# A change to a kernel

A Trainium2 kernel in Tile for eight cores. Each change is traced through the code before it is run; then its result is given, and at the end why.

## The inputs

From the reference program:

~~~python
kernel_name = 'mk_perceiver_d1_seqx_r4_761e1c'
~~~

The reference program's inputs, by name, type and shape, before any split over the cores:

~~~text
x: bfloat16 [2, 256, 256]
ctx_1024: bfloat16 [2, 4096, 256]
L0_xattn_w_q: bfloat16 [256, 256]
L0_xattn_w_kv: bfloat16 [256, 32]
L0_xattn_w_concat: bfloat16 [256, 256]
L0_attn_W_qkv: bfloat16 [256, 3072]
L0_attn_b_qkv: bfloat16 [3072]
L0_attn_W_out: bfloat16 [1024, 256]
L0_attn_b_out: bfloat16 [256]
L0_ffn_gate_w: bfloat16 [16, 256]
L0_ffn_gate_bias: bfloat16 [16]
L0_ffn_Wg: bfloat16 [16, 128, 256]
L0_ffn_Wu: bfloat16 [16, 128, 256]
L0_ffn_Wd: bfloat16 [16, 256, 128]
L0_ffn_Ws_g: bfloat16 [256, 256]
L0_ffn_Ws_u: bfloat16 [256, 256]
L0_ffn_Ws_d: bfloat16 [256, 256]
~~~

## The kernel

This version passes the check below. Parts that the changes do not touch are left out, as marked.

~~~python
import concourse.bass as bass
import concourse.tile as tile
from concourse import mybir
from concourse.masks import make_identity
BF = mybir.dt.bfloat16
F32 = mybir.dt.float32
ACT = mybir.ActivationFunctionType
ALU = mybir.AluOpType
AX = mybir.AxisListType
ET = mybir.EngineType
ALL = [list(range(8))]
R8 = ("core_a", "core_b", "hbm")
R4 = ("core_b", "hbm")
def input_shard_spec():
    return {
        "x": ("core_a", R4, None),
        "ctx_1024": ("core_a", R4, None),
        "L0_ffn_Wg": (R8, None, None),
        "L0_ffn_Wu": (R8, None, None),
        "L0_ffn_Wd": (R8, None, None),
        "L0_ffn_Ws_g": (R8, None),
        "L0_ffn_Ws_u": (R8, None),
        "L0_ffn_Ws_d": (R8, None),
    }
VW = 17
WG, WU, WD, WSG, WSU, WSD, WTOT = 0, 512, 1024, 1536, 1600, 1664, 1728
def kernel(tc, ins, outs):
    nc = tc.nc
    V, S, G, T, SP = nc.vector, nc.scalar, nc.gpsimd, nc.tensor, nc.sync
    mm = T.matmul
# ... lines 31 to 35 left out
    ):
        tiles = {}
        def tl(shape, dt, name):
            if name not in tiles:
                tiles[name] = cp.tile(shape, dt, name=name)
            return tiles[name]
        def bk(bank, name, dt=F32, n=1):
            return pp.tile([128, (512 if dt == F32 else 1024) * n], dt, offset=2048 * bank, name=name)
        x_in = tl([64, 256], BF, "x_in")
# ... lines 45 to 49 left out
        S.dma_start(out=ctx[:, 0:2, :], in_=csrc[:, 0:2, :])
        SP.dma_start(out=wkv[:], in_=ins["L0_xattn_w_kv"].rearrange("(c p) n -> p c n", p=128))
        S.dma_start(out=ctx[:, 2:4, :], in_=csrc[:, 2:4, :])
# ... lines 53 to 65 left out
        wc = tl([128, 2, 256], BF, "wc")
        wout = tl([128, 8, 256], BF, "wout")
        def kw(par, J):
            return (J // 2) * 4 + par * 2 + J % 2
        def late_loads():
            SP.dma_start(out=wqkv[:, :, 1024:2048], in_=wqs[:, :, 1024:2048])
            for hf in range(2):
                SP.dma_start(out=wc[64 * hf:64 * hf + 64], in_=ins["L0_xattn_w_concat"][128 * hf:128 * hf + 128].rearrange("(t p) n -> p t n", t=2))
            for s_ in range(2):
                for a_ in range(2):
                    SP.dma_start(out=wout[64 * s_:64 * s_ + 64, 4 * a_:4 * a_ + 4, :], in_=ins["L0_attn_W_out"].rearrange("(m s a d) n -> s a d m n", s=2, a=2, d=64)[s_, a_])
            SP.dma_start(out=wqkv[:, :, 0:1024], in_=wqs[:, :, 0:1024])
            SP.dma_start(out=wqkv[:, :, 2048:3072], in_=wqs[:, :, 2048:3072])
        bq = tl([128, 8], BF, "bq")
        bv = tl([128, 8], BF, "bv")
        bo = tl([1, 256], BF, "bo")
# ... lines 82 to 95 left out
        ident = tl([128, 128], BF, "ident")
# ... lines 97 to 100 left out
        G.affine_select(out=mask[:], in_=mask[:], compare_op=ALU.is_ge, fill=0.0, base=0, pattern=[[-16, 4]], channel_multiplier=1)
        G.affine_select(out=mask[:], in_=mask[:], compare_op=ALU.is_ge, fill=0.0, base=15, pattern=[[16, 4]], channel_multiplier=-1)
        pay = tl([128, 1024 + 8 * VW], BF, "pay")
        PA = 256 + 8 * VW
# ... lines 105 to 109 left out
        def kcol(ch):
            return ch * 128 if ch < 2 else PA + (ch - 2) * 128
        pv = pay[:, 256:PA].rearrange("p (c v) -> p c v", v=VW)
        G.memset(pv[:, :, 16:17], 1.0)
        onesm = tl([128, 128], BF, "onesm")
        G.memset(onesm[:], 1.0 / 256)
        ones1 = tl([1, 64], BF, "ones1")
# ... lines 117 to 131 left out
        g8 = tl([64, 8], F32, "g8")
        G.memset(g8[:], -1e30)
        def pe_warm(dst, n):
            for _ in range(n):
                mm(dst, lhsT=zer[:, 0:128], rhs=zer[:, 0:dst.shape[-1]], start=True, stop=True, skip_group_check=True)
# ... lines 137 to 145 left out
        G.tensor_tensor(out=rs[:], in0=ve[:], in1=mhalf[0:64, 0:1], op=ALU.pow)
# ... lines 147 to 150 left out
        ctxT = tl([128, 2, 1024], BF, "ctxT")
        def ctx_T(p, eng, bank):
            ps = bk(bank, f"cps{p}", BF)
            for k in range(2):
                for c in range(2):
                    T.transpose(ps[:, (c * 2 + k) * 128:(c * 2 + k + 1) * 128], ctx[:, 2 * p + k, c * 128:(c + 1) * 128], ident[:])
            eng(ctxT[:, :, p * 256:(p + 1) * 256], ps[:, 0:512].rearrange("p (c k) -> p c k", c=2))
        def ctx_K(p, eng, bank):
            ps = bk(bank, f"kps{p}")
            for c in range(2):
                mm(ps[0:64, 0:256], lhsT=wk8[:, c].rearrange("p a b -> p (a b)"), rhs=ctxT[:, c, p * 256:(p + 1) * 256], start=(c == 0), stop=(c == 1))
            eng(pay[0:64, kcol(2 * p):kcol(2 * p) + 256], ps[0:64, 0:256])
        vps_ = [None]
        def ctx_V(p):
            for ch in (2 * p, 2 * p + 1):
                for c in range(2):
                    mm(vps_[0][:, ch * 16:(ch + 1) * 16], lhsT=ctxT[:, c, ch * 128:(ch + 1) * 128], rhs=wkv[:, c, 16:32], start=(ch == 0 and c == 0), stop=(c == 1), skip_group_check=True)
        ctx_T(0, S.copy, 0)
        pe_warm(wz[:, 0:256], 1)
        ctx_T(1, S.copy, 1)
        tps = bk(5, "tps1", BF)
        for c in range(2):
            T.transpose(tps[:, c * 64:(c + 1) * 64], xn[:, c * 128:(c + 1) * 128], ident[0:64, 0:64])
        xnT = tl([128, 2, 64], BF, "xnT")
        V.tensor_copy(xnT[:].rearrange("p c f -> p (c f)"), tps[:, 0:128])
        pe_warm(wz[:, 0:256], 1)
        qps = bk(6, "qps")
        for ht in range(4):
# ... lines 179 to 181 left out
        for hf in range(2):
            V.tensor_tensor(
                out=Qbd[0:64, hf],
                in0=qps[0:64, hf * 128:(hf + 1) * 128].rearrange("p (o q) -> p o q", o=1).to_broadcast([64, 4, 128]),
                in1=mask[:].rearrange("p (b o) -> p b o", o=1).to_broadcast([64, 4, 128]), op=ALU.mult,
            )
        ko = [tl([128, PA], BF, f"koa{j}") for j in range(3)], [tl([128, 768], BF, f"kob{j}") for j in range(3)]
# ... lines 189 to 192 left out
        NIT = 32
        def kt(i, n=128):
            s_, ch = order[i]
            return pay[0:n, kcol(ch):kcol(ch) + 128] if s_ == 0 else (ko[0][s_ - 1][0:n, ch * 128:(ch + 1) * 128] if ch < 2 else ko[1][s_ - 1][0:n, (ch - 2) * 128:(ch - 1) * 128])
        def vt(i):
            s_, ch = order[i]
            return pv[:, ch, :] if s_ == 0 else ko[0][s_ - 1][:, 256 + ch * VW:256 + (ch + 1) * VW]
        sps, Pt = {}, {}
        units = [[(0, 0), (1, 0)], [(0, 1), (1, 1)]] + [[(c, 0), (c, 1)] for c in range(2, NIT)]
        def do_S(i):
            if i >= NIT:
                pe_warm(bk(6, f"wz{i}"), 2 if i == NIT else 1)
                return
            sps[i] = bk(2 * (i % 2), f"sps{i}", F32, 2)
            for u, (c, hf) in enumerate(units[i]):
                mm(sps[i][:, u * 512:(u + 1) * 512], lhsT=kt(c), rhs=Qbd[:, hf].rearrange("p a b -> p (a b)"), start=True, stop=True)
        def do_exp(i):
            Pt[i] = wp.tile([128, 1024], BF, name=f"P{i}", tag="P", bufs=7)
            S.activation(Pt[i][:], sps[i][:], ACT.Exp, scale=0.25)
        def ops_floor():
            mm(ops_[0][:, 0:8 * VW], lhsT=onesb[:], rhs=tinyx[:].rearrange("p a b -> p (a b)"), start=True, stop=False, skip_group_check=True)
        def do_PV(i):
            for u, (c, hf) in enumerate(units[i]):
                for rb in range(4):
                    j = hf * 4 + rb
                    mm(
                        ops_[0][:, j * VW:(j + 1) * VW], lhsT=Pt[i][:, (u * 4 + rb) * 128:(u * 4 + rb + 1) * 128], rhs=vt(c),
                        start=False, stop=(i == NIT - 1), skip_group_check=True,
                    )
        ctx_K(1, S.copy, 5)
# ... lines 223 to 239 left out
        tb = [0]
        def pt(name, dt=BF):
            tb[0] ^= 1
            return bk(5 + tb[0], name, dt)
        bg = {}
        def at(i):
            def deco(f):
                bg.setdefault(i, []).append(f)
                return f
            return deco
        every_a = tl([128, 8, PA], BF, "every_a")
        every_b = tl([64, 8, 768], BF, "every_b")
        def gather(dst, src, nm):
            with tc.collective(replica_groups=ALL, shared_outs=[dst], sems=1) as cc:
                n = cc.remote_dma_broadcast_einops(dst, src, remote_sem=cc.sems[0], repeat="R p f -> S p R f")
                cc.wait_inc(cc.sems[0], n, acquire=[dst])
        slots = {}
        @at(0)
        def _():
            with tc.collective(replica_groups=ALL, shared_outs=[every_a[:], every_b[:]], sems=2) as cc:
                n = cc.remote_dma_broadcast_einops(every_a[:], pay[:, 0:PA], remote_sem=cc.sems[0], repeat="R p f -> S p R f")
                m = cc.remote_dma_broadcast_einops(every_b[:], pay[0:64, PA:], remote_sem=cc.sems[1], repeat="R p f -> S p R f")
                G.memset(wqkv[0:1, 0, 1024:1026], 0.0)
                cc.wait_inc(cc.sems[0], n, acquire=[every_a[:]])
                cc.wait_inc(cc.sems[1], m, acquire=[every_b[:]])
            late_loads()
        @at(1)
        def _():
            pid = V.partition_id()
            for j in range(3):
                slots[j] = V.snap((pid // 4) * 4 + (pid + (j + 1)) % 4)
            slots["b"] = V.snap((pid // 4) * 4)
        def take(j, b):
            ev = every_b if b else every_a
            V.tensor_copy((ko[1][j][0:64] if b else ko[0][j][:]).rearrange("p (o f) -> p o f", o=1), ev[:, bass.ds(slots[j], 1), :])
# ... lines 275 to 279 left out
        def wtr(m, off):
            ps = pt(f"wps{m}")
            for e in range(2):
                for c in range(2):
                    k = e * 2 + c
                    T.transpose(ps[:, k * 128:(k + 1) * 128], wnat[:, m, e, c * 128:(c + 1) * 128] if m < 2 else wdn[:, e, c, :], ident[:])
            V.tensor_copy(wt[:, off:off + 512], ps[:, 0:512])
        at(6)(lambda: wtr(0, WG))
# ... lines 288 to 291 left out
        def _():
            ps = pt("wps3")
            for n in range(3):
                for c in range(2):
                    k = n * 2 + c
                    T.transpose(ps[:, k * 32:(k + 1) * 32], wsn[:, n, c * 128:(c + 1) * 128], ident[0:32, 0:32])
            V.tensor_copy(wt[:, WSG:WSG + 192], ps[:, 0:192])
            gather(wall[:], wt[:], "w")
            for m, off in ((0, WSG), (1, WSU)):
                for c in range(2):
                    G.tensor_copy(wsT[:, m, c, :].rearrange("p (r f) -> p r f", r=8), wall[:, :, off + c * 32:off + c * 32 + 32])
        wkT = tl([128, 8, 256], BF, "wkT")
        def wk_tr(J):
            ps = pt(f"wk{J}")
            for jj in range(2):
                j = J * 2 + jj
                for c in range(2):
                    T.transpose(ps[:, (jj * 2 + c) * 128:(jj * 2 + c + 1) * 128], wqkv[:, c, 1024 + j * 128:1024 + (j + 1) * 128], ident[:])
            V.tensor_scalar(out=wkT[:, 2 * J:2 * J + 2, :].rearrange("p a b -> p (a b)"), in0=ps[:, 0:512], scalar1=0.125, scalar2=None, op0=ALU.mult)
        for J in range(4):
            at(21 + 2 * J)(lambda J=J: wk_tr(J))
# ... lines 313 to 321 left out
        def _():
            V.tensor_scalar(out=xc[:], in0=x_in[:], scalar1=mv[:, 0:1], scalar2=None, op0=ALU.subtract)
            V.tensor_copy(xch[:], xc[:])
            V.tensor_tensor(out=xcl[:], in0=xc[:], in1=xch[:], op=ALU.subtract)
        bqx = tl([128, 8, 64], BF, "bqx")
        at(15)(lambda: V.tensor_copy(bqx[:], bq[:].rearrange("p (j o) -> p j o", o=1).to_broadcast([128, 8, 64])))
        @at(16)
        def _():
            V.reduce_sum(out=wmean[:, 0:2], in_=wc[:], axis=AX.X)
            V.tensor_scalar(out=wmean[:, 0:2], in0=wmean[:, 0:2], scalar1=1.0 / 256, scalar2=None, op0=ALU.mult)
            for t in range(2):
                V.tensor_scalar(out=wcc[:, t], in0=wc[:, t], scalar1=wmean[:, t:t + 1], scalar2=None, op0=ALU.subtract)
        def wo_mean(k4):
            V.reduce_sum(out=wmean[:, 2 + k4 * 4:6 + k4 * 4], in_=wout[:, 4 * k4:4 * k4 + 4], axis=AX.X)
            V.tensor_scalar(out=wmean[:, 2 + k4 * 4:6 + k4 * 4], in0=wmean[:, 2 + k4 * 4:6 + k4 * 4], scalar1=1.0 / 256, scalar2=None, op0=ALU.mult)
            for k in range(4 * k4, 4 * k4 + 4):
                V.tensor_scalar(out=woutc[:, k], in0=wout[:, k], scalar1=wmean[:, 2 + k:3 + k], scalar2=None, op0=ALU.subtract)
        at(17)(lambda: wo_mean(0))
        at(19)(lambda: wo_mean(1))
        acc = [None]
        gwT = tl([128, 2, 16], F32, "gwT")
        gb5 = tl([64, 16], F32, "gb5")
# ... lines 344 to 347 left out
        def _():
            V.reduce_sum(out=bmean[:], in_=bo[:], axis=AX.X)
            V.tensor_scalar(out=bmean[:], in0=bmean[:], scalar1=1.0 / 256, scalar2=None, op0=ALU.mult)
            V.tensor_scalar(out=boc[:], in0=bo[:], scalar1=bmean[:], scalar2=None, op0=ALU.subtract)
            V.tensor_copy(ident32[:], ident[0:64, 0:64])
            V.reduce_sum(out=gm1[:], in_=gw[:], axis=AX.X)
            V.tensor_scalar(out=gm1[:], in0=gm1[:], scalar1=1.0 / 256, scalar2=None, op0=ALU.mult)
            V.tensor_scalar(out=gwc[:], in0=gw[:], scalar1=gm1[:], scalar2=None, op0=ALU.subtract)
        def acc_start():
            acc[0] = bk(7, "acc")
            a = acc[0]
            for c in range(2):
                mm(a[:, c * 64:(c + 1) * 64], lhsT=xch[:, c * 128:(c + 1) * 128], rhs=ident[0:64, 0:64], start=(c == 0), stop=False, skip_group_check=True)
            for c in range(2):
                mm(a[:, c * 64:(c + 1) * 64], lhsT=xcl[:, c * 128:(c + 1) * 128], rhs=ident[0:64, 0:64], start=False, stop=False, skip_group_check=True)
            mm(a[0:64, 128:384], lhsT=ident[0:64, 0:64], rhs=x_in[:], start=False, stop=False, skip_group_check=True)
        def const_c(ks):
            for k in ks:
                for c in range(2):
                    mm(acc[0][:, c * 64:(c + 1) * 64], lhsT=woutc[:, k, c * 128:(c + 1) * 128], rhs=bv[:, k:k + 1].to_broadcast([128, 64]), start=False, stop=False, skip_group_check=True)
        def const_r(ks):
            for k in ks:
                mm(acc[0][:, 128:384], lhsT=bv[:, k:k + 1].to_broadcast([128, 128]), rhs=wout[:, k, :], start=False, stop=False, skip_group_check=True)
        @at(14)
        def _():
            ps = pt("gwp", F32)
            for c in range(2):
                T.transpose(ps[:, c * 16:(c + 1) * 16], gwc[:, c * 128:(c + 1) * 128], ident32[0:16, 0:16])
            mm(ps[0:64, 32:48], lhsT=ones1[:], rhs=gb[:], start=True, stop=True, skip_group_check=True)
            V.tensor_scalar(out=gwT[:].rearrange("p a b -> p (a b)"), in0=ps[:, 0:32], scalar1=0.5, scalar2=None, op0=ALU.mult)
            V.scalar_tensor_tensor(out=gb5[:], in0=idx[:], scalar=-2.0 ** -22, in1=ps[0:64, 32:48], op0=ALU.mult, op1=ALU.add)
            V.tensor_scalar(out=gb5[:], in0=gb5[:], scalar1=0.5, scalar2=None, op0=ALU.add)
        x1ps_ = [None]
        def x1_start():
            x1ps_[0] = bk(5, "x1ps")
            for c in range(2):
                mm(x1ps_[0][:, c * 64:(c + 1) * 64], lhsT=xch[:, c * 128:(c + 1) * 128], rhs=ident[0:64, 0:64], start=(c == 0), stop=False, skip_group_check=True)
        epsr = tl([1, 64], F32, "epsr")
        one_f = tl([1, 64], F32, "one_f")
        G.memset(epsr[:], 256e-5)
        G.memset(one_f[:], 1.0)
        for i in range(NIT):
            if i > 1:
                do_exp(i)
                do_S(i + 2)
            if i == 3:
                ops_floor()
            for k in ((), (), (), (0, 1), (2, 3), (4, 5))[i] if i < 6 else (i,):
                do_PV(k)
            for f in bg.get(i, ()):
                f()
        x3 = tl([64, 256], BF, "x3")
        okall = tl([128, 8, 8], BF, "okall")
        flag = tl([128, 1], mybir.dt.int32, "flag")
        negones = tl([8, 128], BF, "negones")
        G.memset(negones[:], -1.0)
        def true_max(ssb, Ps):
            id32 = tl([128, 128], F32, "id32")
            V.tensor_copy(id32[:], ident[:])
            mx = tl([128, 8], F32, "mx")
            for b in range(8):
                ps = bk(4 + b % 2, f"tmx{b}")
                for kc_ in range(2):
                    T.transpose(ps[:, kc_ * 128:(kc_ + 1) * 128], ssb[:, kc_, b * 128:(b + 1) * 128], id32[:])
                V.tensor_reduce(out=mx[:, b:b + 1], in_=ps[:, 0:256], op=ALU.max, axis=AX.X)
            mB = bk(0, "mB", F32, 2)
            for b in range(8):
                mm(mB[:, b * 128:(b + 1) * 128], lhsT=mx[:, b:b + 1].to_broadcast([128, 128]), rhs=id32[:], start=True, stop=True)
            for kc_ in range(2):
                V.tensor_tensor(out=ssb[:, kc_, :], in0=ssb[:, kc_, :], in1=mB[:], op=ALU.subtract)
                S.activation(Ps[:, kc_, :], ssb[:, kc_, :], ACT.Exp)
        def slow_cross():
            segs = [(pay[0:64, 0:256], pay[0:64, PA:PA + 768])] + [(ko[0][j][0:64, 0:256], ko[1][j][0:64, :]) for j in range(3)]
            mx4 = tl([128, 8, 4], F32, "mx4")
            for j in range(8):
                hf, rb = divmod(j, 4)
                for g4 in range(4):
# ... lines 425 to 427 left out
                    for lo, r in ((0, sa), (256, sb[:, 0:256]), (512, sb[:, 256:768])):
                        mm(ps[:, lo:lo + r.shape[-1]], lhsT=qb, rhs=r, start=True, stop=True, skip_group_check=True)
                    V.tensor_reduce(out=mx4[:, j, g4:g4 + 1], in_=ps[:], op=ALU.max, axis=AX.X)
            mxb = tl([128, 8], BF, "mxb")
            V.tensor_reduce(out=mxb[:], in_=mx4[:], op=ALU.max, axis=AX.X)
            mtp = bk(6, "mtp", BF)
            T.transpose(mtp[0:8, 0:128], mxb[:], ident[:])
            mT = tl([8, 128], BF, "mT")
            V.tensor_copy(mT[:], mtp[0:8, 0:128])
            maug = tl([8, 8, 128], BF, "maug")
            V.tensor_tensor(out=maug[:], in0=mT[:].rearrange("p (o q) -> p o q", o=1).to_broadcast([8, 8, 128]), in1=ident[0:8, 0:8].rearrange("p (j o) -> p j o", o=1).to_broadcast([8, 8, 128]), op=ALU.mult)
            mflat = maug[:].rearrange("p a b -> p (a b)")
            ops_[0] = bk(4, "ops2")
            ops_floor()
            for i in range(NIT):
# ... lines 443 to 447 left out
                P = wp.tile([128, 1024], BF, name=f"PS{i}", tag="P", bufs=7)
                S.activation(P[:], ps[:], ACT.Exp, scale=0.25)
                for j in range(8):
                    mm(ops_[0][:, j * VW:(j + 1) * VW], lhsT=P[:, j * 128:(j + 1) * 128], rhs=vt(i), start=False, stop=(i == NIT - 1), skip_group_check=True)
        def warm(n):
            for _ in range(n):
                mm(acc[0][:, 450:512], lhsT=zer[:, 0:128], rhs=zer[:, 0:62], start=False, stop=False, skip_group_check=True)
        def tail(slow):
            x1_start()
            x1ps = x1ps_[0]
            acc_start()
            a = acc[0]
            o3 = ops_[0][:, 0:8 * VW].rearrange("p (j v) -> p j v", v=VW)
            rdall = tl([128, 16, 1], F32, "rdall")
            rden = rdall[:, 0:8]
            V.reciprocal(rden, o3[:, :, 16:17])
            on = tl([128, 8, 16], BF, "on")
            V.tensor_tensor(out=on[:], in0=o3[:, :, 0:16], in1=rden.to_broadcast([128, 8, 16]), op=ALU.mult)
            ps = bk(6, "otp", BF)
            T.transpose(ps[:, 0:128], on[:].rearrange("p a b -> p (a b)"), ident[:])
            for c in range(2):
                mm(a[:, c * 64:(c + 1) * 64], lhsT=boc[:, c * 128:(c + 1) * 128], rhs=ones1[:], start=False, stop=False, skip_group_check=True)
            warm(8)
            oT = tl([128, 128], BF, "oT")
            V.tensor_copy(oT[:], ps[:, 0:128])
            for c in range(2):
                for t in range(2):
                    mm(x1ps[:, c * 64:(c + 1) * 64], lhsT=wcc[:, t, c * 128:(c + 1) * 128], rhs=oT[:, t * 64:(t + 1) * 64], start=False, stop=(t == 1), skip_group_check=True)
            x1T = tl([128, 2, 64], BF, "x1T")
            V.tensor_copy(x1T[:].rearrange("p a b -> p (a b)"), x1ps[:, 0:128])
# ... lines 478 to 485 left out
            gsc = tl([64, 64], F32, "gsc")
            V.scalar_tensor_tensor(out=gsc[:], in0=vps[0:64, 0:64], scalar=1.0 / 256, in1=ident32[:], op0=ALU.mult, op1=ALU.mult, accum_out=veb[:])
            rq = tl([64, 1], F32, "rq")
            G.tensor_tensor(out=rq[:], in0=veb[:], in1=mhalf[0:64, 0:1], op=ALU.pow)
# ... lines 490 to 497 left out
            rBp = bk(5, "rBp")
            mm(rBp[:, 0:64], lhsT=rq[:].to_broadcast([64, 128]), rhs=ident32[:], start=True, stop=True)
            for c in range(2):
                for t in range(2):
                    mm(a[:, c * 64:(c + 1) * 64], lhsT=wcc[:, t, c * 128:(c + 1) * 128], rhs=oT[:, t * 64:(t + 1) * 64], start=False, stop=False, skip_group_check=True)
            xT = tl([128, 2, 4, 64], BF, "xT")
            V.tensor_copy(xT[:].rearrange("p c r f -> p r c f"), ev2[:, bass.ds(slots["b"], 4), :].rearrange("p r (c f) -> p r c f", c=2))
            sqk = tl([128, 2, 4, 64], BF, "sqk")
            G.tensor_tensor(out=sqk[:], in0=xT[:], in1=xT[:], op=ALU.mult)
            QS = tl([128, 8, 64], BF, "QS")
            QR = tl([128, 8, 64], BF, "QR")
            for hf in range(2):
                sl = slice(4 * hf, 4 * hf + 4)
                V.tensor_tensor(out=QR[:, sl], in0=q2s[:, hf * 256:(hf + 1) * 256].rearrange("p (j q) -> p j q", j=4), in1=rBp[:, 0:64].rearrange("p (o q) -> p o q", o=1).to_broadcast([128, 4, 64]), op=ALU.mult)
            for hf in range(2):
                sl = slice(4 * hf, 4 * hf + 4)
                V.tensor_tensor(out=QS[:, sl], in0=QR[:, sl], in1=bqx[:, sl], op=ALU.add)
            def xk(c, kc_):
                return xT[:, c, 2 * kc_:2 * kc_ + 2, :].rearrange("p r f -> p (r f)")
            def v_mm(kc_, half, bank):
                vp = bk(bank, f"v{kc_}{half}")
                for c in range(2):
                    mm(vp[:], lhsT=xk(c, kc_), rhs=wqkv[:, c, 2048 + half * 512:2048 + (half + 1) * 512], start=(c == 0), stop=(c == 1))
                return vp
            def v_out(vp, kc_, half, act):
                o, i_ = vs[:, kc_, half * 8:(half + 1) * 8, 0:64], vp[:].rearrange("p (h d) -> p h d", d=64)
                if act:
                    S.activation(o, i_, ACT.Copy, scale=rk[:, kc_:kc_ + 1])
                else:
                    V.tensor_scalar(out=o, in0=i_, scalar1=rk[:, kc_:kc_ + 1], scalar2=None, op0=ALU.mult)
            vp00 = v_mm(0, 0, 6)
            vp01 = v_mm(0, 1, 4)
            gps = [[bk(0, "g00"), bk(1, "g01")], [bk(2, "g10"), bk(3, "g11")]]
            Gs = tl([128, 2, 1024], BF, "Gs")
            def g_mm(c):
                for j in range(8):
                    for hp in range(2):
                        mm(
                            gps[c][hp][:, j * 64:(j + 1) * 64],
                            lhsT=wkT[64 * hp:64 * hp + 64, j, c * 128:(c + 1) * 128],
                            rhs=QS[64 * hp:64 * hp + 64, j, :], start=True, stop=True, skip_group_check=True,
                        )
            g_mm(0)
            vkp = a[:, 448:450]
            for kc_ in range(2):
                for c in range(2):
                    mm(vkp[:, kc_:kc_ + 1], lhsT=sqk[:, c, 2 * kc_:2 * kc_ + 2, :].rearrange("p r f -> p (r f)"), rhs=onesm[:, 0:1], start=False, stop=(c == 1), skip_group_check=True)
            g_mm(1)
            vp10 = v_mm(1, 0, 5)
            vk = tl([128, 2], F32, "vk")
            rk = tl([128, 2], F32, "rk")
            S.copy(Gs[:, 0, 0:512], gps[0][0][:])
            V.tensor_copy(Gs[:, 0, 512:1024], gps[0][1][:])
            V.tensor_scalar(out=vk[:], in0=vkp[:, 0:2], scalar1=1e-5, scalar2=None, op0=ALU.add)
            G.tensor_tensor(out=rk[:], in0=vk[:], in1=mhalf[:, 0:2], op=ALU.pow)
            S.copy(Gs[:, 1, 0:512], gps[1][0][:])
            V.tensor_copy(Gs[:, 1, 512:1024], gps[1][1][:])
            Ps = tl([128, 2, 1024], BF, "Ps")
            ssb = tl([128, 2, 1024], F32, "ssb") if slow else None
            s2 = [bk(0, "s20", F32, 2), bk(2, "s21", F32, 2)]
            def s_mm(kc_, halves=(0, 1)):
                for c in range(2):
                    for half in halves:
                        mm(s2[kc_][:, half * 512:(half + 1) * 512], lhsT=xk(c, kc_), rhs=Gs[:, c, half * 512:(half + 1) * 512], start=(c == 0), stop=(c == 1))
            def s_out(kc_, cs=slice(0, 1024)):
                if slow:
                    S.activation(ssb[:, kc_, cs], s2[kc_][:, cs], ACT.Copy, scale=rk[:, kc_:kc_ + 1])
                else:
                    S.activation(Ps[:, kc_, cs], s2[kc_][:, cs], ACT.Exp, scale=rk[:, kc_:kc_ + 1], bias=m60[:])
            s_mm(0)
            v_out(vp00, 0, 0, False)
            v_out(vp01, 0, 1, False)
            s_out(0)
            s_mm(1, (0,))
            vp11 = v_mm(1, 1, 6)
            s_mm(1, (1,))
            s_out(1, slice(0, 512))
            s_out(1, slice(512, 1024))
            v_out(vp10, 1, 0, False)
            v_out(vp11, 1, 1, False)
            if slow:
                true_max(ssb, Ps)
            dsl = tl([1, 1], F32, "dsl")
            S.activation(dsl[:], g8[0:1, 0:1], ACT.Silu)
            o2 = tl([128, 8, 64], BF, "o2")
            rd2 = rdall[:, 8:16].rearrange("p (a j) o -> p a j o", a=2)
            o2T = tl([128, 4, 128], BF, "o2T")
            opt = [bk(0, "op0"), bk(1, "op1")]
            def pv2(aa, kc_):
                for jj in range(4):
                    for par in range(2):
                        col = jj * 65
                        pc = aa * 512 + (par * 4 + jj) * 64
                        mm(opt[aa][64 * par:64 * par + 64, col:col + 65], lhsT=Ps[:, kc_, pc:pc + 64], rhs=vs[:, kc_, 2 * (par * 4 + jj) + aa, :], start=False, stop=(kc_ == 1), skip_group_check=True)
            def o2_out(aa):
                opv = opt[aa][:, 0:260].rearrange("p (j v) -> p j v", v=65)
                V.reciprocal(rd2[:, aa], opv[:, :, 64:65])
                V.tensor_tensor(out=o2[:, 4 * aa:4 * aa + 4, :], in0=opv[:, :, 0:64], in1=rd2[:, aa].to_broadcast([128, 4, 64]), op=ALU.mult)
            def o2_T(aa, eng):
                ps = bk(2 + aa, f"o2t{aa}", BF)
                for J in range(2 * aa, 2 * aa + 2):
                    T.transpose(ps[:, (J % 2) * 128:(J % 2 + 1) * 128], o2[:, 2 * J:2 * J + 2, :].rearrange("p a b -> p (a b)"), ident[:])
                eng(o2T[:, 2 * aa:2 * aa + 2, :].rearrange("p a b -> p (a b)"), ps[:, 0:256])
            def o2_proj(aa):
                for J in range(2 * aa, 2 * aa + 2):
                    for par in range(2):
                        for c in range(2):
                            mm(a[:, c * 64:(c + 1) * 64], lhsT=woutc[:, kw(par, J), c * 128:(c + 1) * 128], rhs=o2T[:, J, par * 64:(par + 1) * 64], start=False, stop=(J == 3 and par == 1), skip_group_check=True)
            for aa in range(2):
                mm(opt[aa][:, 0:260], lhsT=onesb[:], rhs=tinys[:].rearrange("p a b -> p (a b)"), start=True, stop=False, skip_group_check=True)
                pv2(aa, 0)
            pv2(0, 1)
            o2_out(0)
            for t in range(2):
                mm(a[0:64, 128:384], lhsT=oT[:, t * 64:(t + 1) * 64], rhs=wc[:, t, :], start=False, stop=False, skip_group_check=True)
            mm(a[0:64, 128:384], lhsT=ones1[:], rhs=bo[:], start=False, stop=False, skip_group_check=True)
            pv2(1, 1)
            const_r((0, 1))
            o2_T(0, S.copy)
            o2_out(1)
            const_r((2, 3))
            o2_T(1, V.tensor_copy)
            o2_proj(0)
            const_r((4,))
            o2_proj(1)
            if not slow:
                ok1 = tl([128, 16], F32, "ok1")
                ok2 = tl([128, 16], F32, "ok2")
                okb = tl([128, 8], BF, "okb")
                rf = rdall[:].rearrange("p a b -> p (a b)")
                G.tensor_scalar(out=ok1[:], in0=rf, scalar1=1e-34, scalar2=None, op0=ALU.is_ge)
                G.tensor_scalar(out=ok2[:], in0=rf, scalar1=1e29, scalar2=None, op0=ALU.is_le)
                G.tensor_tensor(out=ok1[:], in0=ok1[:], in1=ok2[:], op=ALU.mult)
                G.tensor_tensor(out=okb[:], in0=ok1[:, 0:8], in1=ok1[:, 8:16], op=ALU.mult)
                gather(okall[:], okb[:], "ok")
            x2f = tl([128, 2, 64], F32, "x2f")
            x2b = tl([128, 2, 64], BF, "x2b")
            S.copy(x2b[:].rearrange("p a b -> p (a b)"), a[:, 0:128])
            V.tensor_copy(x2f[:].rearrange("p a b -> p (a b)"), a[:, 0:128])
            gq = [bk(0, "gq0"), bk(1, "gq1")]
            pe_warm(gq[0][:, 0:256], 3)
            lg = bk(2, "lg")
            var = bk(6, "var")
            mm(var[0:64, 0:64], lhsT=one_f[:], rhs=epsr[:], start=True, stop=False)
            for c in range(2):
                mm(var[0:64, 0:64], lhsT=x2b[:, c, :], rhs=x2b[:, c, :], start=False, stop=(c == 1))
            for c in range(2):
                mm(lg[0:64, 0:16], lhsT=x2f[:, c, :], rhs=gwT[:, c, :], start=(c == 0), stop=(c == 1))
            def rows(Js):
                for J in Js:
                    for par in range(2):
                        mm(a[0:64, 128:384], lhsT=o2T[:, J, par * 64:(par + 1) * 64], rhs=wout[:, kw(par, J), :], start=False, stop=(J == 3 and par == 1), skip_group_check=True)
            rows((0, 1))
            const_r((5, 6))
            ve2 = tl([64, 1], F32, "ve2")
            V.scalar_tensor_tensor(out=gsc[:], in0=var[0:64, 0:64], scalar=1.0 / 256, in1=ident32[:], op0=ALU.mult, op1=ALU.mult, accum_out=ve2[:])
            r2 = tl([64, 1], F32, "r2")
            G.tensor_tensor(out=r2[:], in0=ve2[:], in1=mhalf[0:64, 0:1], op=ALU.pow)
            th = tl([64, 16], F32, "th")
            S.activation(th[:], lg[0:64, 0:16], ACT.Tanh, scale=r2[:])
            r2B = bk(3, "r2B")
            mm(r2B[:, 0:64], lhsT=r2[:].to_broadcast([64, 128]), rhs=ident32[:], start=True, stop=True)
            if not slow:
                mm(a[:, 384:448], lhsT=onesm[:], rhs=okall[:].rearrange("p a b -> p (a b)"), start=False, stop=True, skip_group_check=True)
                oks = tl([128, 64], BF, "oks")
                okm = tl([128, 1], F32, "okm")
                S.activation(oks[:], a[:, 384:448], ACT.Copy, accum_out=okm[:])
                G.tensor_scalar(out=flag[:], in0=okm[:], scalar1=32.0 - 1.0 / 512, scalar2=None, op0=ALU.is_lt)
            r2p = tl([64, 1], F32, "r2p")
            G.tensor_scalar(out=r2p[:], in0=r2[:], scalar1=1.0, scalar2=None, op0=ALU.add)
            x2T = tl([128, 2, 64], BF, "x2T")
            V.tensor_tensor(out=x2T[:], in0=x2f[:], in1=r2B[:, 0:64].rearrange("p (o q) -> p o q", o=1).to_broadcast([128, 2, 64]), op=ALU.mult)
            sfc = tl([64, 16], F32, "sfc")
            V.scalar_tensor_tensor(out=sfc[:], in0=th[:], scalar=0.5, in1=gb5[:], op0=ALU.mult, op1=ALU.add)
            s4 = sfc[:].rearrange("p (g e) -> p g e", e=4)
            pr = tl([64, 4, 6], F32, "pr")
            V.tensor_tensor(out=pr[:, :, 0:2], in0=s4[:, :, 0:2], in1=s4[:, :, 2:4], op=ALU.add)
            V.tensor_tensor(out=pr[:, :, 2:5], in0=s4[:, :, 0:3], in1=s4[:, :, 1:4], op=ALU.add)
            V.tensor_tensor(out=pr[:, :, 5:6], in0=s4[:, :, 0:1], in1=s4[:, :, 3:4], op=ALU.add)
            sc = tl([64, 16], F32, "sc")
            V.tensor_scalar(out=sc[:], in0=th[:], scalar1=0.5, scalar2=0.5, op0=ALU.mult, op1=ALU.add)
            V.tensor_reduce(out=g8[:, 0:4], in_=pr[:], op=ALU.max, axis=AX.X)
            gm = tl([64, 8], F32, "gm")
            V.max(out=gm[:], in_=g8[:])
            pen = tl([64, 4], F32, "pen")
            V.tensor_scalar(out=pen[:], in0=g8[:, 0:4], scalar1=gm[:, 1:2], scalar2=-1e30, op0=ALU.is_lt, op1=ALU.mult)
            msk = tl([64, 16], F32, "msk")
            V.tensor_tensor(out=msk[:].rearrange("p (g e) -> p g e", e=4), in0=s4, in1=pen[:].rearrange("p (g o) -> p g o", o=1).to_broadcast([64, 4, 4]), op=ALU.add)
            em = tl([64, 8], F32, "em")
            V.max(out=em[:], in_=msk[:])
            cw = tl([64, 16], F32, "cw")
            sm = tl([64, 1], F32, "sm")
            V.scalar_tensor_tensor(out=cw[:], in0=msk[:], scalar=em[:, 3:4], in1=sc[:], op0=ALU.is_ge, op1=ALU.mult, accum_out=sm[:])
            V.tensor_scalar(out=sm[:], in0=sm[:], scalar1=1e-20, scalar2=None, op0=ALU.add)
            V.reciprocal(sm[:], sm[:])
            cwb = tl([64, 16], BF, "cwb")
            V.tensor_scalar(out=cwb[:], in0=cw[:], scalar1=sm[:], scalar2=2.5, op0=ALU.mult, op1=ALU.mult)
            sg = tl([128, 1152], BF, "sg")
            uu = tl([128, 1152], BF, "uu")
            gu = tl([128, 1024], BF, "gu")
            hh = tl([128, 1152], BF, "hh")
            shp = bk(6, "shp")
            uq = [bk(4, "uq0"), bk(5, "uq1")]
            def proj(e):
                for m, off in ((0, WG), (1, WU)):
                    if e < 16:
                        dst = (gq, uq)[m][e // 8][:, (e % 8) * 64:(e % 8 + 1) * 64]
                    else:
                        dst = shp[:, m * 128 + (e - 16) * 64:m * 128 + (e - 15) * 64]
                    for c in range(2):
                        o = off + (e % 2) * 256 + c * 128
                        lt = wall[:, e // 2, o:o + 128] if e < 16 else wsT[:, m, c, (e - 16) * 128:(e - 15) * 128]
                        mm(dst, lhsT=lt, rhs=x2T[:, c, :], start=(c == 0), stop=(c == 1))
            ORD = (0, 2, 1, 3)
            for q4 in ORD:
                for e in range(4 * q4, 4 * q4 + 4):
                    proj(e)
                cs = slice(q4 * 256, (q4 + 1) * 256)
                ls = slice((q4 % 2) * 256, (q4 % 2 + 1) * 256)
                S.activation(sg[:, cs], gq[q4 // 2][:, ls], ACT.Silu)
                S.copy(uu[:, cs], uq[q4 // 2][:, ls])
            cwp = [bk(2, "cwp0"), bk(3, "cwp1")]
            for e in range(16):
                mm(cwp[e // 8][:, (e % 8) * 64:(e % 8 + 1) * 64], lhsT=cwb[:, e:e + 1].to_broadcast([64, 128]), rhs=ident[0:64, 0:64], start=True, stop=True)
            rows((2, 3))
            const_r((7,))
            proj(16)
            proj(17)
            S.activation(sg[:, 1024:1152], shp[:, 0:128], ACT.Silu)
            S.copy(uu[:, 1024:1152], shp[:, 128:256])
            x2 = tl([64, 256], F32, "x2")
            xsum = tl([64, 1], F32, "xsum")
            S.activation(x2[:], a[0:64, 128:384], ACT.Copy, accum_out=xsum[:])
            mr = tl([64, 1], F32, "mr")
            G.tensor_scalar(out=mr[:], in0=xsum[:], scalar1=-1.0 / 256, scalar2=r2[:], op0=ALU.mult, op1=ALU.mult)
            x2s = tl([64, 256], F32, "x2s")
            S.activation(x2s[:], x2[:], ACT.Identity, scale=r2p[:], bias=mr[:])
            yp = bk(6, "yp")
            k = 0
            def down(e):
                nonlocal k
                if e < 16:
                    rt = wall[:, e // 2, WD + (e % 2) * 256:WD + (e % 2) * 256 + 256]
                else:
                    rt = wall[:, :, WSD + (e - 16) * 32:WSD + (e - 16) * 32 + 32]
                mm(yp[0:64, 0:256], lhsT=hh[:, e * 64:(e + 1) * 64], rhs=rt, start=(k == 0), stop=(k == 17))
                k += 1
            def gated(q4):
                cs = slice(q4 * 256, (q4 + 1) * 256)
                V.tensor_tensor(out=gu[:, cs], in0=sg[:, cs], in1=uu[:, cs], op=ALU.mult)
            def weighted(q4):
                cs = slice(q4 * 256, (q4 + 1) * 256)
                V.tensor_tensor(out=hh[:, cs], in0=gu[:, cs], in1=cwp[q4 // 2][:, (q4 % 2) * 256:(q4 % 2 + 1) * 256], op=ALU.mult)
                for e in range(4 * q4, 4 * q4 + 4):
                    down(e)
# ... lines 753 to 756 left out
            weighted(ORD[1])
            V.tensor_tensor(out=hh[:, 1024:1152], in0=sg[:, 1024:1152], in1=uu[:, 1024:1152], op=ALU.mult)
            weighted(ORD[2])
            down(16)
            down(17)
            weighted(ORD[3])
            if not slow:
                bad = nc.values_load(flag[0:1, 0:1], engines=(ET.PE, ET.Activation, ET.DVE, ET.Pool), min_val=0, max_val=1, skip_runtime_bounds_check_because="a comparison result, 0 or 1")
            V.tensor_tensor(out=x3[:], in0=yp[0:64, 0:256], in1=x2s[:], op=ALU.add)
            return None if slow else bad
        bad = tail(False)
# ... lines 768 to 774 left out
~~~

## The check

Each version is built for the chip and then run in the instruction-level simulator with its race detector on. The run must end, and the outputs must be finite and agree with the reference within bounds. A version can fail by a data race, a semaphore race, a deadlock, NaN or inf, wrong values, a read of memory that it has not written, or a refusal by the build. The simulator fills memory that was never written with NaN and refuses most reads of bytes that still belong to an earlier tile. Tile gives a tile its slot at its first write; tiles of one tag take their slots in the order in which the code first writes them, while other ready work may be reordered; a deadlock over slots is found when the kernel is built.

## Change 1, to the kernel above

~~~diff
--- before.py
+++ after.py
@@ -360,14 +360,17 @@
                 mm(a[:, c * 64:(c + 1) * 64], lhsT=xch[:, c * 128:(c + 1) * 128], rhs=ident[0:64, 0:64], start=(c == 0), stop=False, skip_group_check=True)
             for c in range(2):
                 mm(a[:, c * 64:(c + 1) * 64], lhsT=xcl[:, c * 128:(c + 1) * 128], rhs=ident[0:64, 0:64], start=False, stop=False, skip_group_check=True)
-            mm(a[0:64, 128:384], lhsT=ident[0:64, 0:64], rhs=x_in[:], start=False, stop=False, skip_group_check=True)
         def const_c(ks):
             for k in ks:
                 for c in range(2):
                     mm(acc[0][:, c * 64:(c + 1) * 64], lhsT=woutc[:, k, c * 128:(c + 1) * 128], rhs=bv[:, k:k + 1].to_broadcast([128, 64]), start=False, stop=False, skip_group_check=True)
+        rowb = [None]
+        def rows_start():
+            rowb[0] = bk(6, "rowb")
+            mm(rowb[0][0:64, 0:256], lhsT=ident[0:64, 0:64], rhs=x_in[:], start=True, stop=False, skip_group_check=True)
         def const_r(ks):
             for k in ks:
-                mm(acc[0][:, 128:384], lhsT=bv[:, k:k + 1].to_broadcast([128, 128]), rhs=wout[:, k, :], start=False, stop=False, skip_group_check=True)
+                mm(rowb[0][0:64, 0:256], lhsT=bv[:, k:k + 1].to_broadcast([128, 64]), rhs=wout[:, k, :], start=False, stop=False, skip_group_check=True)
         @at(14)
         def _():
             ps = pt("gwp", F32)
@@ -514,9 +517,10 @@
                 V.tensor_tensor(out=QS[:, sl], in0=QR[:, sl], in1=bqx[:, sl], op=ALU.add)
             def xk(c, kc_):
                 return xT[:, c, 2 * kc_:2 * kc_ + 2, :].rearrange("p r f -> p (r f)")
-            def v_mm(kc_, half, bank):
-                vp = bk(bank, f"v{kc_}{half}")
-                for c in range(2):
+            def v_mm(kc_, half, bank, cs=(0, 1), vp=None):
+                if vp is None:
+                    vp = bk(bank, f"v{kc_}{half}")
+                for c in cs:
                     mm(vp[:], lhsT=xk(c, kc_), rhs=wqkv[:, c, 2048 + half * 512:2048 + (half + 1) * 512], start=(c == 0), stop=(c == 1))
                 return vp
             def v_out(vp, kc_, half, act):
@@ -543,7 +547,7 @@
                 for c in range(2):
                     mm(vkp[:, kc_:kc_ + 1], lhsT=sqk[:, c, 2 * kc_:2 * kc_ + 2, :].rearrange("p r f -> p (r f)"), rhs=onesm[:, 0:1], start=False, stop=(c == 1), skip_group_check=True)
             g_mm(1)
-            vp10 = v_mm(1, 0, 5)
+            vp10 = v_mm(1, 0, 5, (0,))
             vk = tl([128, 2], F32, "vk")
             rk = tl([128, 2], F32, "rk")
             S.copy(Gs[:, 0, 0:512], gps[0][0][:])
@@ -569,6 +573,7 @@
             v_out(vp01, 0, 1, False)
             s_out(0)
             s_mm(1, (0,))
+            v_mm(1, 0, 5, (1,), vp10)
             vp11 = v_mm(1, 1, 6)
             s_mm(1, (1,))
             s_out(1, slice(0, 512))
@@ -577,8 +582,6 @@
             v_out(vp11, 1, 1, False)
             if slow:
                 true_max(ssb, Ps)
-            dsl = tl([1, 1], F32, "dsl")
-            S.activation(dsl[:], g8[0:1, 0:1], ACT.Silu)
             o2 = tl([128, 8, 64], BF, "o2")
             rd2 = rdall[:, 8:16].rearrange("p (a j) o -> p a j o", a=2)
             o2T = tl([128, 4, 128], BF, "o2T")
@@ -603,23 +606,29 @@
                     for par in range(2):
                         for c in range(2):
                             mm(a[:, c * 64:(c + 1) * 64], lhsT=woutc[:, kw(par, J), c * 128:(c + 1) * 128], rhs=o2T[:, J, par * 64:(par + 1) * 64], start=False, stop=(J == 3 and par == 1), skip_group_check=True)
+            def rows(Js):
+                for J in Js:
+                    for par in range(2):
+                        mm(rowb[0][0:64, 0:256], lhsT=o2T[:, J, par * 64:(par + 1) * 64], rhs=wout[:, kw(par, J), :], start=False, stop=(J == 3 and par == 1), skip_group_check=True)
             for aa in range(2):
                 mm(opt[aa][:, 0:260], lhsT=onesb[:], rhs=tinys[:].rearrange("p a b -> p (a b)"), start=True, stop=False, skip_group_check=True)
                 pv2(aa, 0)
+            rows_start()
             pv2(0, 1)
             o2_out(0)
             for t in range(2):
-                mm(a[0:64, 128:384], lhsT=oT[:, t * 64:(t + 1) * 64], rhs=wc[:, t, :], start=False, stop=False, skip_group_check=True)
-            mm(a[0:64, 128:384], lhsT=ones1[:], rhs=bo[:], start=False, stop=False, skip_group_check=True)
+                mm(rowb[0][0:64, 0:256], lhsT=oT[:, t * 64:(t + 1) * 64], rhs=wc[:, t, :], start=False, stop=False, skip_group_check=True)
             pv2(1, 1)
-            const_r((0, 1))
             o2_T(0, S.copy)
             o2_out(1)
-            const_r((2, 3))
+            dsl = tl([1, 1], F32, "dsl")
+            S.activation(dsl[:], g8[0:1, 0:1], ACT.Silu)
+            const_r((0, 1, 2))
+            o2_proj(0)
             o2_T(1, V.tensor_copy)
-            o2_proj(0)
-            const_r((4,))
+            const_r((3, 4, 5))
             o2_proj(1)
+            rows((0, 1))
             if not slow:
                 ok1 = tl([128, 16], F32, "ok1")
                 ok2 = tl([128, 16], F32, "ok2")
@@ -635,33 +644,29 @@
             S.copy(x2b[:].rearrange("p a b -> p (a b)"), a[:, 0:128])
             V.tensor_copy(x2f[:].rearrange("p a b -> p (a b)"), a[:, 0:128])
             gq = [bk(0, "gq0"), bk(1, "gq1")]
-            pe_warm(gq[0][:, 0:256], 3)
             lg = bk(2, "lg")
-            var = bk(6, "var")
+            var = bk(3, "var")
             mm(var[0:64, 0:64], lhsT=one_f[:], rhs=epsr[:], start=True, stop=False)
             for c in range(2):
                 mm(var[0:64, 0:64], lhsT=x2b[:, c, :], rhs=x2b[:, c, :], start=False, stop=(c == 1))
             for c in range(2):
                 mm(lg[0:64, 0:16], lhsT=x2f[:, c, :], rhs=gwT[:, c, :], start=(c == 0), stop=(c == 1))
-            def rows(Js):
-                for J in Js:
-                    for par in range(2):
-                        mm(a[0:64, 128:384], lhsT=o2T[:, J, par * 64:(par + 1) * 64], rhs=wout[:, kw(par, J), :], start=False, stop=(J == 3 and par == 1), skip_group_check=True)
-            rows((0, 1))
-            const_r((5, 6))
+            mm(rowb[0][0:64, 0:256], lhsT=ones1[:], rhs=bo[:], start=False, stop=False, skip_group_check=True)
+            const_r((6, 7))
+            rows((2, 3))
             ve2 = tl([64, 1], F32, "ve2")
             V.scalar_tensor_tensor(out=gsc[:], in0=var[0:64, 0:64], scalar=1.0 / 256, in1=ident32[:], op0=ALU.mult, op1=ALU.mult, accum_out=ve2[:])
             r2 = tl([64, 1], F32, "r2")
             G.tensor_tensor(out=r2[:], in0=ve2[:], in1=mhalf[0:64, 0:1], op=ALU.pow)
             th = tl([64, 16], F32, "th")
             S.activation(th[:], lg[0:64, 0:16], ACT.Tanh, scale=r2[:])
-            r2B = bk(3, "r2B")
+            r2B = bk(7, "r2B")
             mm(r2B[:, 0:64], lhsT=r2[:].to_broadcast([64, 128]), rhs=ident32[:], start=True, stop=True)
             if not slow:
-                mm(a[:, 384:448], lhsT=onesm[:], rhs=okall[:].rearrange("p a b -> p (a b)"), start=False, stop=True, skip_group_check=True)
+                mm(rowb[0][:, 256:320], lhsT=onesm[:], rhs=okall[:].rearrange("p a b -> p (a b)"), start=False, stop=True, skip_group_check=True)
                 oks = tl([128, 64], BF, "oks")
                 okm = tl([128, 1], F32, "okm")
-                S.activation(oks[:], a[:, 384:448], ACT.Copy, accum_out=okm[:])
+                S.activation(oks[:], rowb[0][:, 256:320], ACT.Copy, accum_out=okm[:])
                 G.tensor_scalar(out=flag[:], in0=okm[:], scalar1=32.0 - 1.0 / 512, scalar2=None, op0=ALU.is_lt)
             r2p = tl([64, 1], F32, "r2p")
             G.tensor_scalar(out=r2p[:], in0=r2[:], scalar1=1.0, scalar2=None, op0=ALU.add)
@@ -692,11 +697,18 @@
             V.reciprocal(sm[:], sm[:])
             cwb = tl([64, 16], BF, "cwb")
             V.tensor_scalar(out=cwb[:], in0=cw[:], scalar1=sm[:], scalar2=2.5, op0=ALU.mult, op1=ALU.mult)
+            x2 = tl([64, 256], F32, "x2")
+            xsum = tl([64, 1], F32, "xsum")
+            S.activation(x2[:], rowb[0][0:64, 0:256], ACT.Copy, accum_out=xsum[:])
+            mr = tl([64, 1], F32, "mr")
+            G.tensor_scalar(out=mr[:], in0=xsum[:], scalar1=-1.0 / 256, scalar2=r2[:], op0=ALU.mult, op1=ALU.mult)
+            x2s = tl([64, 256], F32, "x2s")
+            G.tensor_scalar(out=x2s[:], in0=x2[:], scalar1=r2p[:], scalar2=mr[:], op0=ALU.mult, op1=ALU.add)
             sg = tl([128, 1152], BF, "sg")
             uu = tl([128, 1152], BF, "uu")
             gu = tl([128, 1024], BF, "gu")
             hh = tl([128, 1152], BF, "hh")
-            shp = bk(6, "shp")
+            shp = bk(7, "shp")
             uq = [bk(4, "uq0"), bk(5, "uq1")]
             def proj(e):
                 for m, off in ((0, WG), (1, WU)):
@@ -719,20 +731,11 @@
             cwp = [bk(2, "cwp0"), bk(3, "cwp1")]
             for e in range(16):
                 mm(cwp[e // 8][:, (e % 8) * 64:(e % 8 + 1) * 64], lhsT=cwb[:, e:e + 1].to_broadcast([64, 128]), rhs=ident[0:64, 0:64], start=True, stop=True)
-            rows((2, 3))
-            const_r((7,))
             proj(16)
             proj(17)
             S.activation(sg[:, 1024:1152], shp[:, 0:128], ACT.Silu)
             S.copy(uu[:, 1024:1152], shp[:, 128:256])
-            x2 = tl([64, 256], F32, "x2")
-            xsum = tl([64, 1], F32, "xsum")
-            S.activation(x2[:], a[0:64, 128:384], ACT.Copy, accum_out=xsum[:])
-            mr = tl([64, 1], F32, "mr")
-            G.tensor_scalar(out=mr[:], in0=xsum[:], scalar1=-1.0 / 256, scalar2=r2[:], op0=ALU.mult, op1=ALU.mult)
-            x2s = tl([64, 256], F32, "x2s")
-            S.activation(x2s[:], x2[:], ACT.Identity, scale=r2p[:], bias=mr[:])
-            yp = bk(6, "yp")
+            yp = bk(0, "yp")
             k = 0
             def down(e):
                 nonlocal k
~~~

### Trace

1. The hunks in order.
 - `acc_start` loses the `x_in` matmul. `rows_start` allocates `rowb` in bank 6. `const_r` now writes `rowb[0][0:64, 0:256]` with a 64-column stationary operand.
 - `v_mm` takes `cs` and `vp`. `vp10` (bank 5) is computed in two parts.
 - The `dsl` Silu moves later.
 - `rows` moves up and targets `rowb`. `rows_start()` follows the `pv2(aa, 0)` loop. The `bo`, `const_r` and `o2_proj` calls are reordered.
 - `pe_warm` on `gq[0]` goes. `var` moves from bank 6 to 3, `r2B` from 3 to 7, and the `okall` product from `a[:, 384:448]` to `rowb[0][:, 256:320]`.
 - `x2`, `mr` and `x2s` move before the projections, and `x2s` moves to GpSimd.
 - `shp` moves from bank 6 to 7, and `yp` from 6 to 0.

2. Does the row sum keep every term? The old terms were x_in, two `wc` products, `bo`, `const_r` for k = 0..7 and `rows` for J = 0..3. The new order is x_in (start=True), `wc` t = 0 and 1, `const_r((0, 1, 2))`, `const_r((3, 4, 5))`, `rows((0, 1))`, `bo`, `const_r((6, 7))`, `rows((2, 3))`. Each k and each J appears once. `lhsT=bv[:, k:k + 1].to_broadcast([128, 64])` gives M = 64, which matches the 64 output partitions. The sum is complete before `S.activation(x2[:], rowb[0][0:64, 0:256], ...)`.

3. Is `o2T` written before its new readers? `o2_proj(0)` reads J = 0, 1, which `o2_T(0, S.copy)` writes ahead of it. `o2_proj(1)` and `rows((2, 3))` read J = 2, 3 after `o2_T(1, V.tensor_copy)`. Tile derives those waits from the tile accesses.

4. The split `vp10`. Part one is c = 0 with start=True in bank 5, and part two is c = 1 with stop=True through the same tile object. Between them the matmuls go to banks 0 to 3: `s_mm(0)` to banks 0 and 1, `s_mm(1, (0,))` to bank 2. No start touches bank 5 in between, so the bits stay set and c = 1 adds. The only reader, `v_out(vp10, 1, 0, False)`, comes later. Bank 5's earlier tile `rBp` had its last read in the `QR` products. Nothing breaks here.

5. Bank succession in the tail.
 - Bank 6: `vp00`, then `vp11`, then `rowb`. `v_out(vp11, 1, 1, False)` is written before `rows_start()`.
 - Bank 3: `o2t1`, then `var`, then `cwp1`. `o2t1` is copied inside `o2_T(1)`, and `var` is read by the `ve2` instruction before `cwp` exists.
 - Bank 7: `acc`, then `r2B`, then `shp`. The last printed uses of `a` are the `x2b` and `x2f` copies. `r2B` is read by `x2T`, which `proj(16)` also needs. Lines 753 to 756 are left out, so a later use of `a` there cannot be excluded, and none is assumed.
 - Bank 0: `op0`, then `gq0`, then `yp`. The copies for q4 = 0 and 1 precede the first `down`.
 No cycle of releases appears, since each old tile's last reader is written before the new tile's first writer and depends on nothing behind it.

6. New operands. `G.tensor_scalar(out=x2s[:], in0=x2[:], scalar1=r2p[:], scalar2=mr[:], ...)` uses SBUF tiles only, with two F32 [64, 1] scalars. GpSimd touches no PSUM. `mr` also comes from GpSimd on the same 64 partitions, and Tile orders it. The formula x2·(1 + r2) − mean·r2 is the old one. The moved `dsl` reads `g8[0:1, 0:1]`, filled with -1e30 at the start; `V.tensor_reduce(out=g8[:, 0:4], ...)` still comes after.

7. Removal of `pe_warm(gq[0][:, 0:256], 3)`. Is any column of `gq` now read unwritten? `proj(0)` to `proj(3)` write columns 0 to 255, and the Silu then reads columns 0 to 255. q4 = 1 covers 256 to 511. All are written with a start at c = 0.

8. The written bits in bank 6. `mm(rowb[0][0:64, 0:256], lhsT=ident[0:64, 0:64], ..., start=True, ...)` has M = 64. The Trainium skill's PSUM page states that a start clears the bits of the whole 2 KiB bank, but only over the 32-partition quadrants written. That is quadrants 0 and 1, partitions 0 to 63. Every other matmul up to the `okall` one writes `rowb[0][0:64, ...]`. Quadrants 2 and 3 therefore keep the bits left by the previous tile, `vp11`: 128 partitions by 512 columns, all set.

9. The next access is `mm(rowb[0][:, 256:320], lhsT=onesm[:], ..., start=False, ...)`. `onesm` is [128, 128], so M = 128. On partitions 0 to 63, columns 256 to 319, the bits are clear and the product overwrites. On partitions 64 to 127 the bits are set, and by the same rule the matmul adds to the data present, the V projection in `vp11`. Those 64 × 64 words were never written as `rowb`. Formerly the product went to `acc`, whose first start had M = 128 from `lhsT=xch[:, c * 128:(c + 1) * 128]` and cleared all four quadrants. That clearing is lost with the move.

10. Does the stale half reach a result? `S.activation(oks[:], rowb[0][:, 256:320], ACT.Copy, accum_out=okm[:])` covers all 128 partitions, and `flag` becomes wrong on 64 to 127. The register load reads `flag[0:1, 0:1]`, partition 0 only, where the bits were cleared. So the printed decision about the slow path stays right, and the stale values are finite. Wrong outputs do not follow.

11. Does the check object anyway? It refuses most reads of bytes that still belong to an earlier tile. An accumulation with the bit set reads its destination, and on partitions 64 to 127 those bytes still belong to `vp11`. This happens on every schedule, because `rows_start` follows `vp11` in the bank and nothing between them starts on those quadrants. The doubt is whether the simulator counts an accumulating matmul as such a read; the Trainium skill does not say.

12. Weighing. Row terms, bank succession, the split group and the GpSimd operands hold. One access stands out: the 128-partition `okall` product added onto a bank cleared over 64 partitions only. Its numbers are harmless at partition 0, so a pass remains possible if only later reads are tested. Under the stated rule it takes another tile's data in, and the likelier forecast is a refusal at that matmul or at the `oks` read.

Verdict before the run: it reads memory that it has not written, or goes out of bounds (chance of passing: 42 in 100).

### Result

The version read memory that it had not written, or went out of bounds.

~~~text
concourse.bass_interp.WorkerFailure: Worker process crashed during simulation: 1 (exit code 1), 2 (exit code 1), 3 (exit code 1), 4 (exit code 1), 5 (exit code 1), 6 (exit code 1)
Worker 1 raised RuntimeError: Attempt to read data for psum tensor rowb_1055 (id: 75) accessed memory that's potentially conflicting with
- v11_1024 (line 43, id: 72)
(The other workers' errors are in this exception's `raised`, and on stderr.)
~~~

## Trying a fix

Steps 8, 9 and 11 found this: rowb_1055 is the tile of `rows_start`, and v11_1024 is `vp11`, bank 6's earlier tile. The 64-column start misses partitions 64 to 127 of the `okall` product. Here the start is made to cover 128; `ident[0:64, :]` adds only zero rows.

~~~diff
--- before.py
+++ after.py
@@ -368,5 +368,5 @@
         def rows_start():
             rowb[0] = bk(6, "rowb")
-            mm(rowb[0][0:64, 0:256], lhsT=ident[0:64, 0:64], rhs=x_in[:], start=True, stop=False, skip_group_check=True)
+            mm(rowb[0][:, 0:256], lhsT=ident[0:64, :], rhs=x_in[:], start=True, stop=False, skip_group_check=True)
         def const_r(ks):
             for k in ks:
~~~

The start now clears all four quadrants of bank 6, so the `okall` product overwrites columns 256 to 319 on all 128 partitions before `oks` reads them. Rows 0 to 63 still receive `x_in`, and rows 64 to 127 receive zeros that nothing printed reads. No tile or space is added. The remaining risk is a second fault in the moved banks 0, 3 and 7, behind the crash; the succession of readers makes that unlikely. Chance of passing: 87 in 100.

The patched version passed the check.

The pass confirms that a start over all 128 partitions is enough, and no second fault showed in the simulator; the patched version was not run on a chip. The patch cures the fault and gives up no part of the change. The printed lines show no other accumulation wider than the start of its bank.

## Why change 1 failed

The rule that decides the case is the PSUM page's: a start clears the written bits over the whole bank, but only in the quadrants it writes. Before the change the product went to `acc`, whose first start has M = 128 and so cleared all four quadrants.

On a chip the upper half would hold stale sums, but the printed code loads only `flag[0:1, 0:1]`, whose partition was cleared, so the outputs would be unharmed (not run).

The trace in hindsight. The forecast was right. Steps 8 and 9 decided it and hold; step 11 tied them to the checker.

Step 4's "banks 0 to 3" should read banks 0 to 2, as its own list shows, since the next write to bank 3 is the later `s_mm(1, (1,))`. Step 10's "becomes wrong" is too strong, since the stale sums may or may not turn `flag` on partitions 64 to 127. The row terms recount to one `x_in`, two `wc`, one `bo`, eight `const_r` and four J, each present.

The result answers step 11: the accumulating matmul itself counts as a read, since it writes all the bytes that the `oks` read behind it covers. Step 5's remark on bank 7 depends partly on left-out lines. The patched version leaves the bank moves, the split `vp10` and the GpSimd `x2s` in place, which supports steps 4 to 7 in the simulator.

To carry over. When an accumulating matmul without a start moves to another PSUM bank, compare its partitions with those of the start that opened that bank: quadrants the start did not write keep the earlier tile's bits and data.
